# A change to a kernel

A Trainium2 kernel in raw Bass. Each change is traced through the code before it is run; then its result is given, and at the end why.

## The inputs

From the reference program:

~~~python
kernel_name = 'mk_adaln_attn_ffn_d2_seqx_r8_0fa919'
~~~

The reference program's inputs, by name, type and shape:

~~~text
x: float32 [16, 128, 128]
cond_8: float32 [16, 8]
L0_cond_skill_gate: float32 [8, 128, 512]
L0_cond_skill_up: float32 [8, 128, 512]
L0_cond_skill_down: float32 [8, 512, 128]
L0_cond_shared_gate: float32 [128, 512]
L0_cond_shared_up: float32 [128, 512]
L0_cond_shared_down: float32 [512, 128]
L0_attn_key_in: float32 [256, 4, 128]
L0_attn_value_in: float32 [256, 4, 128]
L0_attn_ln_g: float32 [128]
L0_attn_ln_b: float32 [128]
L0_attn_Wu: float32 [256, 128]
L0_attn_bu: float32 [256]
L0_attn_Wv: float32 [256, 128]
L0_attn_bv: float32 [256]
L0_attn_Wb: float32 [128, 128]
L0_attn_bb: float32 [128]
L0_attn_qqw: float32 [128]
L0_attn_qqb: float32 [128]
L0_attn_qkw: float32 [128]
L0_attn_qkb: float32 [128]
L0_attn_lqw: float32 [128]
L0_attn_lqb: float32 [128]
L0_attn_lkw: float32 [128]
L0_attn_lkb: float32 [128]
L0_attn_Wo: float32 [128, 256]
L0_attn_bo: float32 [128]
L0_attn_w_rel: float32 [127]
L0_cond2_W_base: float32 [128, 128]
L0_cond2_b_base: float32 [128]
L0_cond2_As: float32 [8, 16, 128]
L0_cond2_Bs: float32 [8, 128, 16]
L0_ffn_w_gate: float32 [384, 128]
L0_ffn_w_up: float32 [384, 128]
L0_ffn_w_down: float32 [128, 384]
L1_cond_weight: float32 [8, 128, 128]
L1_cond_mask: float32 [128, 128]
L1_cond_bias: float32 [128]
L1_attn_weight_q: float32 [128, 128]
L1_attn_weight_k: float32 [128, 128]
L1_attn_weight_v: float32 [128, 128]
L1_attn_theta: float32 [128]
L1_cond2_W_up: float32 [8, 256, 128]
L1_cond2_b_up: float32 [8, 256]
L1_cond2_W_gate: float32 [8, 256, 128]
L1_cond2_b_gate: float32 [8, 256]
L1_cond2_W_down: float32 [8, 128, 256]
L1_cond2_b_down: float32 [8, 128]
L1_ffn_sim_matrix: float32 [128, 16]
L1_ffn_gates: float32 [16]
L1_ffn_q_proj: float32 [16, 128, 128]
L1_ffn_k_proj: float32 [16, 128, 128]
L1_ffn_v_proj: float32 [16, 128, 128]
L1_ffn_o_proj: float32 [16, 128, 128]
~~~

## The kernel

This version passes the check below. Parts that the changes do not touch are left out, as marked.

~~~python
from contextlib import ExitStack
import numpy as np
import concourse.bass as bass
from concourse import mybir
F32 = mybir.dt.float32
F16 = mybir.dt.float16
BF16 = mybir.dt.bfloat16
I32 = mybir.dt.int32
I16 = mybir.dt.int16
U16 = mybir.dt.uint16
ALU = mybir.AluOpType
ACT = mybir.ActivationFunctionType
X_AX = mybir.AxisListType.X
NB, S, D = 16, 128, 128
N = NB * S
# ... lines 16 to 25 left out
ISC = float(1.0 / np.sqrt(np.float32(D)))
COLS = ["ln_g", "ln_b", "bu0", "bu1", "bb", "bbs", "qqw", "qqb", "qkw", "qkb", "qqws", "qqbs", "qkws",
        "qkbs", "bo", "b_base", "cbias", "theta"]
CI = {n: i for i, n in enumerate(COLS)}
PK0 = {"WuT": (0, 256), "WvT": (256, 512), "WbT": (512, 640), "WbsT": (640, 768), "WoT": (768, 1024),
       "As": (1024, 1152), "BsT": (1152, 1280), "WbaseT": (1280, 1408), "relb": (1408, 1536)}
PK1 = {"ident": (0, 128), "decT": (128, 256), "amask": (256, 384), "cos": (384, 400), "sin": (400, 416),
       "condR": (416, 432), "sim": (432, 448), "iota16": (448, 704), "kmask": (704, 720)}
PK1N = 720
PKA = {"iota8": (0, 128), "gates": (128, 144)}
PK2 = {"WqT": (0, 128), "WkT": (128, 256), "Wv1": (256, 384)}
PASSES = ((0, 0), (0, 1), (1, 0))
SPLIT = ((0, 0), (1, 0), (0, 1))
# ... lines 39 to 45 stand in the diff
    (("quant_mm", 5), ("pttmm", 4)),
    (("gelu", 48), ("base", 4), ("u0", 4), ("u1", 4), ("v", 8), ("lora", 4), ("ff", 24), ("up16", 3), ("o16", 12), ("x3", 4), ("su", 16), ("z_hi", 64)),
# ... lines 48 to 62 stand in the diff
PLACE = {}
for lane in LANES:
    at = 0
    for signal, count in lane:
        PLACE[signal] = (lane[0][0], at)
        at += count
def home(name):
# ... lines 70 to 73 left out
    def wait_ge(self, name, value):
        of, begin = home(name)
        if self.met.get(of, 0) < begin + value:
            self.met[of] = begin + value
            self.e.wait_ge(self.by_home(of), begin + value)
# ... lines 79 to 84 left out
def program(nc, A, out):
    with ExitStack() as ctx:
# ... lines 87 to 89 left out
        def S(name):
            of, begin = home(name)
            assert begin >= newest.get(of, 0), name
            newest[of] = begin
            raised[name] = raised.get(name, 0) + 1
            return by_home(of)
# ... lines 96 to 99 left out
        BK = [ctx.enter_context(nc.psum_tensor(f"bk{i}", [128, 512], F32)) for i in range(8)]
# ... lines 101 to 103 left out
        STG = sb("STG", [128, 2, 1536])
        XT = sb("XT", [128, N])
        X16 = sb("X16", [128, 2, N], F16)
        QT = sb("QT", [128, N])
        WK = sb("WK", [128, 2, 2048])
        PK0T = sb("PK0T", [128, 1536])
# ... lines 110 to 117 left out
        WEFF = sb("WEFF", [128, N])
# ... lines 119 to 145 left out
        def cc(c):
            return slice(512 * c, 512 * c + 512)
        def bb_(b):
            return slice(128 * b, 128 * b + 128)
        def big(j):
            return RA[:, 2048 * j:2048 * j + 2048]
        def four(ap):
            return ap.rearrange("p (b n) -> p b n", b=4)
# ... lines 154 to 197 left out
        ROUTER, EXP_RT = 35, 17
# ... lines 199 to 221 left out
        L16 = QT[:, 0:1024].bitcast(I16)
# ... lines 223 to 226 left out
        S16 = [WK[:, 1, 1024:2048].bitcast(U16), QT[:, 0:1024].bitcast(U16), QT[:, 1024:2048].bitcast(U16)]
        U16Q = [RC[:, 1024 * j:1024 * j + 1024].bitcast(I16) for j in range(3)]
        OH = [[UP[j][:, 1024 * i:1024 * i + 1024].bitcast(F16) for i in range(2)] for j in range(3)]
        pieces = [(0, slice(0, 1024)), (0, slice(1024, 2048)), (1, slice(0, 2048)), (2, slice(0, 2048))]
        def rq(i):
            return RQ[:, i:i + 1]
        C2W = [WEFF[:, CE * i:CE * i + CE] for i in range(2)] + [PK0T[:, CE * i:CE * i + CE] for i in range(2)]
        C2W += [STG[:, i // 2, CE * (i % 2):CE * (i % 2) + CE] for i in range(4)] + [RC[:, CE * i:CE * i + CE] for i in range(8)]
# ... lines 235 to 242 left out
        WR = [WEFF[:, 512 * i:512 * i + 512] for i in range(4)] + [QT[:, 512 * i:512 * i + 512] for i in range(4)]
        WR += [STG[:, i // 3, 512 * (i % 3):512 * (i % 3) + 512] for i in range(6)] + [PK0T[:, 512 * i:512 * i + 512] for i in range(3)]
        WR += [WBOT[:, 512 * i:512 * i + 512] for i in range(4)] + [RC[:, 512 * i:512 * i + 512] for i in range(12)]
# ... lines 246 to 253 left out
        RW = r16(6)
        QP, KP, VS = big(0), big(1), big(2)
        OT16 = big(3).bitcast(F16).rearrange("p (h n) -> p h n", h=2)
        ZB = big(5)
        zf = [ZB[:, 512 * i:512 * i + 512] for i in range(4)]
        ZH = X16[:, :, :].rearrange("p a (r n) -> p r a n", n=512)
        PP = WK[:, 0, :]
# ... lines 261 to 273 stand in the diff
        def tensor(e):
            q = Eng(e, by_home)
            def up(k):
                kind, a, j = order[k]
                u = idx[k]
                if k >= 3:
                    q.wait_ge(*pair_free(k - 3))
                if kind == "sh":
                    q.wait_ge("sh_lo", j // 2 + 1)
                    q.wait_ge("x_lo", a + 1)
                else:
                    q.wait_ge("gu_lo", u - SHARED + 1)
                    q.wait_ge("x_lo", 4)
                for half, bank in enumerate(pair(k)):
                    if kind == "sh":
                        for n, (wp, xp) in enumerate(PASSES):
                            o = wp * 1536 + 384 * j + 128 * half
                            t = e.matmul(bank[:, :], W16[:, o:o + 128], X16[:, xp, cc(a)], start=(n == 0), stop=(n == 2))
                    else:
                        for jj in range(4):
                            o = 512 * half + 128 * jj
                            for n, (wp, xp) in enumerate(PASSES):
                                t = e.matmul(bank[:, bb_(jj)], GU16[:, u % 3, wp, o:o + 128], X16[:, xp, bb_(a)], start=(n == 0), stop=(n == 2))
                t.then_inc(S("up"), 1)
            def down(k):
# ... lines 299 to 302 left out
                if kind == "sh":
# ... lines 304 to 306 left out
                    for n, (wp, xp) in enumerate(PASSES):
                        o = wp * 1536 + 384 * j + 256
                        t = e.matmul(bank[:, :], W16[:, o:o + 128], H16[:, u % 3, xp, :], start=(j == 0 and n == 0), stop=(j == 3 and n == 2), skip_group_check=True)
                else:
# ... lines 311 to 315 left out
                    for jj in range(4):
                        t = e.matmul(bank[:, bb_(a % 4)], w[:, 1024 + 128 * jj:1152 + 128 * jj], hf[u % 3][:, bb_(jj)], start=(j == 0 and jj == 0), stop=(j == 1 and jj == 3), skip_group_check=True)
                t.then_inc(S("down"), 1)
            def mean(c, bank):
                q.wait_ge("const", 2)
                q.wait_ge("q", c + 1)
                e.matmul(bank[:, :], ONESK[:, :], QT[:, cc(c)], start=True, stop=True).then_inc(S("mean"), 1)
# ... lines 323 to 341 left out
            def weff(c):
# ... lines 343 to 345 left out
                e.matmul(BK[2 + c % 2][:, :], pk0("As"), BSC[:, cc(c)], start=True, stop=True).then_inc(S("weffmm"), 1)
# ... lines 347 to 465 left out
            def zmm(c):
                q.wait_ge("x3", c + 1)
                q.wait_ge("ret_a", 1)
                q.wait_ge(*(("z", c) if c else ("x2", 1)))
                e.matmul(BK[0][:, :], ATT[:, 2, :], X3[:, cc(c)], start=True, stop=True).then_inc(S("zmm"), 1)
            def vvmm(c):
                q.wait_ge("x3", c + 1)
                q.wait_ge(*(("vv", c) if c else ("x2", 2)))
# ... lines 474 to 476 left out
            def ppmm(c):
                q.wait_ge("z", c + 1)
                q.wait_ge(*(("pp", c) if c else ("x2", 3)))
# ... lines 480 to 482 left out
            def x4mm(c):
                q.wait_ge("vv", c + 1)
                q.wait_ge("pp", c + 1)
                q.wait_ge(*(("x4", c) if c else ("x2", 4)))
# ... lines 487 to 489 left out
            def mlp_up(b):
                q.wait_ge(f"c2w{b}", 16)
                q.wait_ge("x4", b // 4 + 1)
                q.wait_ge(*(("hid", 2 * (b - 1)) if b >= 2 else ("x2", 4)))
# ... lines 494 to 496 left out
            def mlp_down(b):
# ... lines 498 to 502 left out
                t.then_inc(S("mlp_down"), 1)
# ... lines 504 to 518 left out
            for b in range(4, 18):
# ... lines 520 to 524 left out
                if b == 15:
                    q.wait_ge("w2", 2)
                    q.wait_ge("vv", 4)
                    for i in range(4):
                        t = e.matmul(BK[1][0:32, bb_(i)], W2[:, i, :], ID16, start=True, stop=True)
                    t.then_inc(S("turn0"), 1)
            def spread_weights(e1):
                q.wait_ge("sel", 16)
                q.wait_ge("wt16", 1)
                q.wait_ge(*(("weighed", e1 - 1) if e1 >= 2 else ("hid", 32)))
                e.matmul(BK[6 + e1 % 2][:, :], SEL[:, bb_(e1)], WT16, start=True, stop=True).then_inc(S("spread"), 1)
            def product(n):
                c, e1 = n // 16, n % 16
                q.wait_ge("zlo", n + 1)
                q.wait_ge("p16", 8)
                if e1 == 0:
                    q.wait_ge("router", ROUTER)
                for m in range(2):
                    if e1 == 0 and c:
                        q.wait_ge(*(("k_out", c) if m else ("qv_out", 2 * c - 1)))
                    for i, (wp, xp) in enumerate(SPLIT):
                        wo = (m * 16 + e1) * 128
                        t = e.matmul(BK[m][:, :], P16[:, wp, wo:wo + 128], ZH[:, n % 4, xp, :], start=(e1 == 0 and i == 0), stop=(e1 == 15 and i == 2))
                    if e1 == 15:
                        t.then_inc(S("qkvmm"), 1)
                if e1 == 0 and c:
                    q.wait_ge("qv_out", 2 * c)
                wo = (32 + e1) * 128
                for b in range(4):
                    for i, (wp, xp) in enumerate(SPLIT):
                        t = e.matmul(BK[2][:, bb_(b)], ZH[:, n % 4, xp, bb_(b)], P16[:, wp, wo:wo + 128], start=(e1 == 0 and b == 0 and i == 0), stop=(e1 == 15 and b == 3 and i == 2), skip_group_check=True)
                if e1 == 15:
                    t.then_inc(S("qkvmm"), 1)
                else:
                    t.then_inc(S("prod_q"), 1)
            def attend(c, i):
                if i == 0:
                    q.wait_ge("qv_out", 2 * c + 1)
                    q.wait_ge("k_out", c + 1)
                    q.wait_ge(*(("ot_lo", c) if c else ("wts", 3)))
                    for b in range(4):
# ... lines 566 to 574 stand in the diff
                    q.wait_ge("ptt", c + 1)
                    q.wait_ge("qv_out", 2 * c + 2)
                    for b in range(4):
# ... lines 578 to 584 stand in the diff
            def output(n):
                c, b, g = groups[n]
                q.wait_ge("ot_lo", c + 1)
                q.wait_ge(*(("acc", 4 * (n - 2)) if n >= 3 else ("wts", 3)))
                for i, (wp, xp) in enumerate(PASSES):
                    t = e.matmul(bank_o(n)[:, :], OT16[:, xp, bb_(4 * c + b)], P16[:, wp, 6144 + 512 * g:6656 + 512 * g], start=(i == 0), stop=(i == 2))
                t.then_inc(S("prod_o"), 1)
            n = 0
            spread_weights(0)
            for k in range(STEPS):
# ... lines 595 to 598 left out
                if k == TURN:
                    for c in (1, 2, 3):
                        q.wait_ge("router", 2 * ROUTER)
                        q.wait_ge("x5", 4)
                        for i in range(4):
                            t = e.transpose(BK[2 + c][0:16, bb_(i)], RW[:, 4 * c + i, :], pk1("ident"))
                        t.then_inc(S("turnw"), 1)
                if LAG <= k < NI + LAG:
                    product(k - LAG)
                if k in attention:
                    attend(*attention[k])
# ... lines 610 to 615 stand in the diff
            e.dma_start(COL[:, :], A["cols"]).then_inc(S("col"), 16)
            e.dma_start(C2B[:, :, :], A["c2b"]).then_inc(S("c2b"), 16)
            e.dma_start(BV[:, :], A["bv"]).then_inc(S("bv"), 16)
            def x_hi(c):
                q.wait_ge(("x0", "x1in", "x2in", "x3in")[c], 16)
                e.activation(X16[:, 0, cc(c)], XT[:, cc(c)], ACT.Copy).then_inc(S("x_hi"), 1)
            def sh_hi(h):
                q.wait_ge(f"sh{h}", 16)
                o = 768 * h
                e.activation(W16[:, o:o + 768], SHW[:, o:o + 768], ACT.Copy, scale=WS).then_inc(S("sh_hi"), 1)
            def gu_hi(u):
# ... lines 627 to 630 left out
                e.activation(GU16[:, u % 3, 0, :], w[:, 0:1024], ACT.Copy, scale=WS).then_inc(S("gu_hi"), 1)
            sh_hi(0)
            x_hi(0)
            q.wait_ge("route", EXP_IN)
            e.activation(sl8(5), sl8(4), ACT.Exp).then_inc(S("route_exp"), 1)
            e.activation(sm(5), sm(4), ACT.Exp).then_inc(S("route_exp"), 1)
            q.wait_ge("theta0", 1)
            e.activation(QS[:, 1:2], QS[:, 0:1], ACT.Exp).then_inc(S("theta"), 1)
            sh_hi(1)
            x_hi(1)
            for k in range(NU + 3):
                if k in idx:
# ... lines 643 to 648 left out
                    e.activation(ge[u % 3], pair(k)[0][:, :], ACT.Gelu_apprx_tanh, scale=1.0 / WS).then_inc(S("gelu"), 1)
                elif k < NU and order[k][0] == "mean":
                    c = order[k][1]
                    q.wait_ge("cent", c + 1)
                    e.activation(SQ[:, cc(c)], QT[:, cc(c)], ACT.Square).then_inc(S("sq"), 1)
                if k - 1 in idx and idx[k - 1] < SHARED:
                    u = idx[k - 1]
                    q.wait_ge("gated", u + 1)
                    if u >= 3:
                        q.wait_ge("down", u - 2)
                    e.activation(H16[:, u % 3, 0, :], hf[u % 3], ACT.Copy).then_inc(S("h_hi"), 1)
                if k < 2:
                    x_hi(2 + k)
                if k == 23:
                    q.wait_ge("pk0", 16)
                    e.activation(AW16[:, 0, :], PK0T[:, 0:640], ACT.Copy, scale=AS).then_inc(S("aw_hi"), 1)
                if k - 3 in idx and order[k - 3][0] == "sh" and order[k - 3][2] == 3:
                    g = order[k - 3][1]
                    q.wait_ge("down", idx[k - 3] + 1)
                    e.activation(QT[:, cc(g)], BK[6 + g % 2][:, :], ACT.Copy, scale=1.0 / WS).then_inc(S("q_sh"), 1)
            q.wait_ge("cent", 4)
            e.activation(SQ[:, cc(3)], QT[:, cc(3)], ACT.Square).then_inc(S("sq"), 1)
# ... lines 671 to 673 left out
            for c in range(4):
                q.wait_ge("xg", c + 1)
                q.wait_ge("weff", 4)
                e.activation(XH[:, 0, cc(c)], dT[:, cc(c)], ACT.Identity, bias=col("ln_b")).then_inc(S("xn_hi"), 1)
            for _, b, dst, name in PROJ:
                for c in range(4):
                    q.wait_ge(name + "mm", c + 1)
                    e.activation(dst[:, cc(c)], BK[4 + c][:, :], ACT.Silu, bias=col(b), scale=1.0 / AS).then_inc(S(name), 1)
                if name == "base":
                    for i in range(3):
                        q.wait_ge("fwt", i + 1)
                        rows = BK[i][:, 0:384].rearrange("p (k n) -> p k n", k=3)
                        e.activation(FW16[:, 0, 3 * i:3 * i + 3, :], rows, ACT.Copy, scale=WS).then_inc(S("fw_hi"), 1)
                    q.wait_ge("ret_amm", 1)
                    e.activation(ATT[:, 2, :], BK[6][:, 0:128], ACT.Copy).then_inc(S("ret_a"), 1)
            for t2 in range(8):
                q.wait_ge("vmm", t2 + 1)
                q.wait_ge("var", 4)
                e.activation(VT[:, 2 * t2:2 * t2 + 2, :], BK[t2 % 4][:, :].rearrange("p (t f) -> p t f", t=2), ACT.Silu, scale=1.0 / AS).then_inc(S("v"), 1)
            def wbot(o):
                q.wait_ge("wbotmm", o + 1)
                q.wait_ge("sin", 32)
                e.activation(WBOT[:, :].rearrange("p (b o j) -> p b o j", b=16, o=8)[:, :, o, :],
                             BK[o % 2][:, 0:256].rearrange("p (b j) -> p b j", b=16), ACT.Copy).then_inc(S("wbot"), 1)
            for o in range(8):
                wbot(o)
            for c in range(4):
                q.wait_ge("loramm", c + 1)
                q.wait_ge("k", 4)
                e.activation(LT[:, cc(c)], BK[c][:, :], ACT.Identity, bias=col("b_base")).then_inc(S("lora"), 1)
            for c in range(4):
                q.wait_ge("quant", Q_STEPS[0])
                q.wait_ge("x1", 4)
                e.activation(L16[:, cc(c)], LT[:, cc(c)], ACT.Identity, scale=rq(0)).then_inc(S("l16"), 1)
            q.wait_ge("ffs", 1)
            for p in range(24):
                wi, j, c = p // 12, p // 4 % 3, p % 4
                q.wait_ge("ffmm", p + 1)
                e.activation((UP, GT)[wi][j][:, cc(c)], BK[p % 7][:, :], ACT.Identity, scale=SLW).then_inc(S("ff"), 1)
            q.wait_ge("pka", 16)
            e.activation(SIG, pka("gates"), ACT.Sigmoid).then_inc(S("sig_gates"), 1)
            for i, (j, h) in enumerate(pieces):
                q.wait_ge("gate16", i + 1)
                e.activation(GT[j][:, h], G16[j][:, h], ACT.Sigmoid, scale=QS[:, 61:62]).then_inc(S("sigmoid"), 1)
                q.wait_ge("sigmoid", i + 1)
                q.wait_ge("l_lo", 4)
                e.activation(S16[j][:, h], GT[j][:, h], ACT.Copy, scale=65536.0).then_inc(S("sig16"), 1)
            for j in range(3):
                q.wait_ge("quant", Q_STEPS[2])
                e.activation(U16Q[j], UP[j], ACT.Identity, scale=rq(2)).then_inc(S("up16"), 1)
            for i, (j, h) in enumerate(pieces):
                if i:
                    q.wait_ge("quant", Q_STEPS[3])
                    e.activation(G16[j][:, h], GT[j][:, h], ACT.Identity, scale=rq(3)).then_inc(S("gated16"), 1)
            for j in range(3):
                for c in range(4):
                    q.wait_ge("quant", Q_STEPS[4])
                    e.activation(G16[j][:, cc(c)], GT[j][:, cc(c)], ACT.Identity, scale=rq(0)).then_inc(S("o16"), 1)
            def x3(c):
                q.wait_ge("x3mm", c + 1)
                e.activation(X3[:, cc(c)], BK[4 + c % 2][:, :], ACT.Identity, bias=col("cbias")).then_inc(S("x3"), 1)
            def z(c):
                q.wait_ge("zmm", c + 1)
                e.activation(ZT[:, cc(c)], BK[0][:, :], ACT.Copy).then_inc(S("z"), 1)
            def vv(c):
                q.wait_ge("vvmm", c + 1)
                e.activation(VV[:, cc(c)], BK[1][:, :], ACT.Copy).then_inc(S("vv"), 1)
            def su(b):
                q.wait_ge("mlp_up", b + 1)
                q.wait_ge("route", BIASES)
                q.wait_ge("o_lo", 12)
                if b >= 3:
                    q.wait_ge("hid", 2 * (b - 2))
                for i in range(2):
                    t = e.activation(SU[b % 3][:, bb_(i)], BK[6 + b % 2][:, bb_(i)], ACT.Silu, bias=BSEL[:, i, b:b + 1])
                t.then_inc(S("su"), 1)
            def x5(c):
                q.wait_ge("mlp_down", 4 * c + 4)
                for i in range(4):
                    b = 4 * c + i
                    t = e.activation(X5[:, bb_(b)], BK[4 + c % 2][:, bb_(i)], ACT.Identity, bias=BSEL[:, 4, b:b + 1])
# ... lines 755 to 758 left out
            def router_exp(c0, c1):
                q.wait_ge("router", ROUTER + EXP_RT if c0 else EXP_RT)
                e.activation(RW[:, 4 * c0:4 * c1, :], RW[:, 4 * c0:4 * c1, :], ACT.Exp).then_inc(S("rt_exp"), 1)
# ... lines 762 to 764 left out
            for b in range(5, 20):
                if b < 16:
                    su(b)
                if b in (6, 10, 14, 18):
                    x5((b - 6) // 4)
                if b == 11:
                    router_exp(0, 1)
# ... lines 772 to 777 stand in the diff
                    q.wait_ge("weighed", k + 1)
                    q.wait_ge("p16", 8)
                    if k >= 4:
                        c, e1 = (k - 4) // 16, (k - 4) % 16
                        q.wait_ge(*(("prod_q", 15 * c + e1 + 1) if e1 < 15 else ("qkvmm", 3 * c + 3)))
                    e.activation(ZH[:, r, 0, :], zf[r], ACT.Copy).then_inc(S("z_hi"), 1)
                if k == 6:
                    router_exp(1, 4)
                if k == SEND:
                    for c in (1, 2, 3):
                        q.wait_ge("turnw", c)
                        e.activation(WTS[:, 512 * c - 512:512 * c], BK[2 + c][0:16, :], ACT.Copy).then_inc(S("wts"), 1)
# ... lines 790 to 797 stand in the diff
                    elif i == 3:
# ... lines 799 to 816 stand in the diff
            tt, ts, stt, red = e.tensor_tensor, e.tensor_scalar, e.scalar_tensor_tensor, e.tensor_reduce
            def then(chain):
                q.wait_ge(chain.name, chain.n)
            def over8(ap):
                return ap.unsqueeze(2).to_broadcast([128, 16, 8])
            def first_max(lg, m, eq, ix, oh):
                red(m, lg, X_AX, ALU.max).then_inc(route.next(), 1)
# ... lines 824 to 828 left out
                red(ix, eq, X_AX, ALU.min).then_inc(route.next(), 1)
# ... lines 830 to 837 left out
            stt(sl8(2), sl8(1), NEG, CONDB[:, :, :], ALU.mult, ALU.add).then_inc(route.next(), 1)
            then(route)
            first_max(sl8(2), sm(2), sl8(0), sm(3), sl8(3))
            ts(SM[:, 1:4:2, :], SM[:, 1:4:2, :], -92.0, -99.0, ALU.min, ALU.max).then_inc(route.next(), 1)
            then(route)
            ts(EIX[:, :, :], SM[:, 1:4:2, :], 99.0, 128.0, ALU.add, ALU.mult).then_inc(route.next(), 1)
# ... lines 844 to 847 left out
            def x_lo(c):
                q.wait_ge("x_hi", c + 1)
                tt(X16[:, 1, cc(c)], XT[:, cc(c)], X16[:, 0, cc(c)], ALU.subtract).then_inc(S("x_lo"), 1)
            def sh_lo(h):
                q.wait_ge("sh_hi", h + 1)
                o = 768 * h
                stt(W16[:, 1536 + o:2304 + o], SHW[:, o:o + 768], WS, W16[:, o:o + 768], ALU.mult, ALU.subtract).then_inc(S("sh_lo"), 1)
            def gu_lo(u):
                q.wait_ge("gu_hi", u - SHARED + 1)
                stt(GU16[:, u % 3, 1, :], slot(u)[0][:, 0:1024], WS, GU16[:, u % 3, 0, :], ALU.mult, ALU.subtract).then_inc(S("gu_lo"), 1)
            sh_lo(0)
            x_lo(0)
            q.wait_ge("col", 16)
            ts(QS[:, 0:1], col("theta"), 0.0, None, ALU.mult).then_inc(S("theta0"), 1)
            sh_lo(1)
            x_lo(1)
            def routing():
                q.wait_ge("route_exp", 2)
                red(sm(6), sl8(5), X_AX, ALU.add).then_inc(route.next(), 1)
                yield
                then(route)
                e.reciprocal(sm(7), sm(6)).then_inc(route.next(), 1)
# ... lines 870 to 874 left out
                tt(sm(9), sm(7), sm(8), ALU.add).then_inc(route.next(), 1)
                yield
                then(route)
                e.reciprocal(sm(9), sm(9)).then_inc(route.next(), 1)
# ... lines 879 to 883 left out
                ts(SM[:, 12:14, :], SM[:, 10:12, :], 1.0 / 12, None, ALU.mult).then_inc(route.next(), 1)
                yield
                then(route)
                stt(SM[:, 10:12, :], SM[:, 10:12, :], 1.0 - 1.0 / 12, SM[:, 12:14, :], ALU.mult, ALU.add).then_inc(route.next(), 1)
                yield
                then(route)
                ts(WCOL[:, :, :], SM[:, 10:12, :], 1.0 / WS, None, ALU.mult).then_inc(route.next(), 1)
                assert route.n == WEIGHTS
                yield
                for k in range(5):
                    q.wait_ge("chosen", k + 1)
                    red(BSEL[:, k, :], sl8(6 + k), X_AX, ALU.add).then_inc(route.next(), 1)
# ... lines 896 to 905 left out
            def prep_attn():
                q.wait_ge("aw_hi", 1)
                stt(AW16[:, 1, :], PK0T[:, 0:640], AS, AW16[:, 0, :], ALU.mult, ALU.subtract).then_inc(prep.next(), 1)
                assert prep.n == PREP["aw"]
            def prep_fw(part):
                if part == 0:
                    q.wait_ge("fw", 16)
                    red(FB, fw3, X_AX, ALU.max, apply_absolute_value=True).then_inc(prep.next(), 1)
# ... lines 914 to 1092 left out
            quant = Steps(S, "quant")
# ... lines 1094 to 1171 left out
            def pp(c):
# ... lines 1173 to 1183 left out
            rt = Steps(S, "router")
            def router(c0, c1):
                bank = BK[3 if c0 else 0]
                sl = slice(4 * c0, 4 * c1)
# ... lines 1188 to 1201 left out
                for _ in range(3):
# ... lines 1203 to 1206 left out
                    stt(rm, rm, -0.5, sq, ALU.mult, ALU.mult).then_inc(rt.next(), 1)
                    yield
                    then(rt)
                    stt(nr, rm, 1.5, nr, ALU.add, ALU.mult).then_inc(rt.next(), 1)
                    yield
                then(rt)
                ts(nr, nr, 1e12, None, ALU.min).then_inc(rt.next(), 1)
# ... lines 1214 to 1221 left out
                for src, m, ix, oh in ((L, m1, j1, O1), (L2, m2, j2, O2)):
                    if src is L2:
                        then(rt)
                        stt(L2, O1, NEG, L, ALU.mult, ALU.add).then_inc(rt.next(), 1)
                        yield
                    then(rt)
                    red(m, src, X_AX, ALU.max).then_inc(rt.next(), 1)
                    yield
                    if src is L:
                        then(rt)
                        ts(rm, m1, 0.0, None, ALU.max).then_inc(rt.next(), 1)
                        yield
                        then(rt)
                        stt(GA, L, 0.0, b16(rm), ALU.max, ALU.subtract).then_inc(rt.next(), 1)
# ... lines 1236 to 1244 left out
                    red(ix, EQ, X_AX, ALU.min).then_inc(rt.next(), 1)
# ... lines 1246 to 1250 left out
                ts(inn, m1, 0.0, None, ALU.is_le).then_inc(rt.next(), 1)
                yield
                then(rt)
                tt(O1, O1, O2, ALU.add).then_inc(rt.next(), 1)
# ... lines 1255 to 1259 left out
                stt(HD, L, 0.0, O1, ALU.is_gt, ALU.add).then_inc(rt.next(), 1)
# ... lines 1261 to 1266 left out
                red(su1, GA, X_AX, ALU.add).then_inc(rt.next(), 1)
                yield
                then(rt)
                e.reciprocal(su1, su1).then_inc(rt.next(), 1)
# ... lines 1271 to 1273 left out
                assert rt.n == (2 * ROUTER if c0 else ROUTER)
                yield
            for job, n in ((pp, 0), (x4, 0), (pp, 1), (x4, 1), (pp, 2), (hid, 0), (x4, 2), (hid, 1), (pp, 3), (hid, 2), (x4, 3), (hid, 3)):
                job(n)
            first = router(0, 1)
# ... lines 1279 to 1287 left out
            ts(W2[:, :, 0:16], w0, 2048.0, None, ALU.mult).then_inc(S("w2"), 1)
            q.wait_ge("w2", 1)
            stt(W2[:, :, 16:32], w0, 2048.0, W2[:, :, 0:16], ALU.mult, ALU.subtract).then_inc(S("w2"), 1)
            def lower(n):
                q.wait_ge("z_hi", n + 1)
                tt(ZH[:, n % 4, 1, :], zf[n % 4], ZH[:, n % 4, 0, :], ALU.subtract).then_inc(S("zlo"), 1)
            def gather(n):
                c, b, g = groups[n]
                t_ = 4 * c + b
                q.wait_ge("prod_o", n + 1)
                q.wait_ge("turned", c + 1)
                q.wait_ge("rw", c + 1)
                for i in range(4):
                    e1 = 4 * g + i
# ... lines 1302 to 1307 stand in the diff
                if k < NI:
                    c, e1 = k // 16, k % 16
                    if c:
                        q.wait_ge(f"wr{8 * (c % 2) + e1 // 2}", 64 if c == 3 else 32)
                    else:
                        q.wait_ge("spread", e1 + 1)
                    q.wait_ge("x5", c + 1)
                    if k >= 4:
                        q.wait_ge("z_hi", k - 3)
                        q.wait_ge("zlo", k - 3)
                    tt(zf[k % 4], X5[:, cc(c)], WR[16 * (c % 2) + e1] if c else BK[6 + e1 % 2][:, :], ALU.mult).then_inc(S("weighed"), 1)
                if 0 < k <= NI:
                    lower(k - 1)
                if k >= 3:
# ... lines 1322 to 1340 stand in the diff
                    c = (k - LAG) // 16
                    q.wait_ge("qkvmm", 3 * c + 2)
                    e.tensor_copy(KP[:, cc(c)], BK[1][:, :]).then_inc(S("k_out"), 1)
# ... lines 1344 to 1349 stand in the diff
            q.wait_ge("c2b", 16)
            for k in range(5):
                e.tensor_tensor(sl8(6 + k), sl8(1), C2B[:, k, :].unsqueeze(1).to_broadcast([128, 16, 8]), ALU.mult).then_inc(S("chosen"), 1)
            q.wait_ge("l1w", 16)
            q.wait_ge("l1m", 16)
            e.tensor_tensor(L1W, L1W, L1M, ALU.mult).then_inc(S("l1p"), 1)
            q.wait_ge("pk1", 16)
            q.wait_ge("col", 16)
            cosT, sinT = pk1("cos"), pk1("sin")
            for i, n in enumerate(("qq", "qk")):
# ... lines 1360 to 1365 left out
                e.tensor_tensor(ROPE[:, o + 2, :], ROPE[:, o + 2, :], ROPE[:, o + 3, :], ALU.add).then_inc(S("rope"), 1)
            q.wait_ge("pk0", 16)
            e.tensor_tensor(ATT[:, 0, :], pk0("relb"), pk1("amask"), ALU.add).then_inc(S("relm"), 1)
            q.wait_ge("rope", 10)
            q.wait_ge("down", UNITS)
            q.wait_ge("q", 4)
            for c in range(4):
                q.wait_ge("base", c + 1)
                for l in range(4 * c, 4 * c + 4):
                    for o, dst in ((0, QQ), (4, QK)):
                        e.tensor_scalar(dst[:, bb_(l)], BASE[:, bb_(l)], ROPE[:, o, l:l + 1], ROPE[:, o + 2, l:l + 1], ALU.mult, ALU.add).then_inc(S("cos"), 1)
# ... lines 1377 to 1380 left out
            for i in range(8):
                src = XF[:, 1024 * (i % 2):1024 * (i % 2) + 1024]
                q.wait_ge(*(("l_lo", 4) if i < 4 else ("o_lo", 12)))
# ... lines 1384 to 1388 left out
        def sync(e):
# ... lines 1390 to 1392 left out
            e.dma_start(XT[:, cc(0)], A["xT"][:, cc(0)]).then_inc(S("x0"), 16)
            e.dma_start(SHW[:, 768:1536], A["w0"][:, 768:1536]).then_inc(S("sh1"), 16)
            for c in range(1, 4):
                e.dma_start(XT[:, cc(c)], A["xT"][:, cc(c)]).then_inc(S(f"x{c}in"), 16)
# ... lines 1397 to 1403 left out
            def fetch(u):
                n = u - SHARED
                to, sem, _ = slot(u)
                if n >= NS:
                    q.wait_ge("down", u - NS + 1)
# ... lines 1409 to 1412 left out
            e.dma_start(PK0T[:, :], A["pk0"]).then_inc(S("pk0"), 16)
# ... lines 1414 to 1424 left out
            def halve(i):
                q.wait_ge(*(("p16", i - 1) if i >= 2 else ("l16", 4)))
                e.dma_start(XF[:, 1024 * (i % 2):1024 * (i % 2) + 1024], A["w2"][:, 1024 * i:1024 * i + 1024]).then_inc(S(f"w2_{i % 2}"), 16)
            def chosen(b):
                e.dma_start(C2W[b], A["w1"][bass.ds(row[b, 0], 128), :]).then_inc(S(f"c2w{b}"), 16)
            q.wait_ge("down", UNITS)
# ... lines 1431 to 1434 left out
            for b in (0, 1, 2, 3, 8, 9, 10, 11):
                q.wait_ge(*(("ffs", 3) if b < 4 else ("ot_ff", 4)))
# ... lines 1437 to 1439 left out
            q.wait_ge("x2", 4)
            e.dma_start(SEL, A["sel"]).then_inc(S("sel"), 16)
            q.wait_ge("wts", 3)
            e.dma_start(wd.ap(), WTS).then_inc(S("wst"), 16)
            def spread(c, e1):
                row = bass.AP(tensor=wd, offset=e1 * 1536 + 512 * (c - 1), ap=[[0, 128], [1, 512]])
                e.dma_start(WR[16 * (c % 2) + e1], row).then_inc(S(f"wr{8 * (c % 2) + e1 // 2}"), 16)
            q.wait_ge("wst", 16)
            q.wait_ge("mlp_down", 16)
            for c in (1, 2):
                for e1 in range(16):
                    spread(c, e1)
# ... lines 1452 to 1462 stand in the diff
        block = ctx.enter_context(nc.Block())
        block.sync(sync)
        block.gpsimd(gpsimd)
        block.scalar(scalar)
        block.vector(vector)
        block.tensor(tensor)
# ... lines 1469 to 1471 left out
def layout(i):
    f = np.float32
    g = {k: np.asarray(v) for k, v in i.items()}
    A = {}
    A["xT"] = g["x"].reshape(N, D).T
    A["condB"] = np.broadcast_to(g["cond_8"][None], (128, 16, 8))
    def moe(gate, up, down):
        parts = [gate.reshape(128, 4, 128), up.reshape(128, 4, 128), down.reshape(4, 128, 128).transpose(1, 0, 2)]
# ... lines 1480 to 1538 left out
    A = {k[3:]: nc.dram_tensor(k, v.shape, mybir.dt.from_np(v.dtype), kind="ExternalInput").ap() for k, v in arrays.items()}
# ... lines 1540 to 1543 left out
~~~

## The check

Each version is built for the chip and then run in the instruction-level simulator with its race detector on. The run must end, and the outputs must be finite and agree with the reference within bounds. A version can fail by a data race, a semaphore race, a deadlock, NaN or inf, wrong values, a read of memory that it has not written, or a refusal by the build. The simulator fills memory that was never written with NaN and refuses most reads of bytes that still belong to an earlier tile.

## Change 1, to the kernel above

~~~diff
--- before.py
+++ after.py
@@ -39,7 +39,7 @@
 LANES = [
     (("up", 48), ("basemm", 4), ("u0mm", 4), ("u1mm", 4), ("vmm", 8), ("kmm", 4), ("gmm", 8), ("womm", 4), ("loramm", 4),
      ("ffmm", 24), ("ffdown", 12), ("x3mm", 4), ("mlp_up", 16), ("prod_q", 60)),
-    (("down", 48), ("weffmm", 4), ("fwt", 3), ("ret_amm", 1), ("wbotmm", 8), ("zmm", 4), ("mlp_down", 16), ("prod_o", 64)),
+    (("down", 48), ("weffmm", 4), ("fwt", 3), ("ret_amm", 1), ("wbotmm", 8), ("zmm", 4), ("mlp_down", 16), ("prod_o", 48), ("tile", 4)),
     (("mean", 4), ("rstd", 4), ("vvmm", 4), ("turn0", 1), ("qkvmm", 12)),
     (("varmm", 4), ("ppmm", 4), ("logits", 4), ("turnw", 3), ("scores", 4)),
     (("x4mm", 4), ("spread", 16), ("xtmm", 4)),
@@ -48,15 +48,15 @@
     (("h_hi", 16), ("norm_sqrt", 1), ("fw_hi", 3), ("ret_a", 1), ("wbot", 8), ("l16", 4), ("sig_gates", 1), ("sigmoid", 4), ("gated16", 3), ("z", 4), ("x5", 4), ("qv_out", 8)),
     (("aw_hi", 1), ("xn_hi", 4), ("sig16", 4), ("vv", 4), ("sqr", 4), ("exp", 16)),
     (("route_exp", 2), ("theta", 1), ("q_sh", 4), ("sq", 4), ("rt_exp", 2), ("ptt", 4)),
-    (("x_hi", 4), ("wt16", 1), ("wts", 3), ("ot_hi", 4)),
+    (("x_hi", 4), ("wt16", 1), ("wts", 3), ("ot_hi", 3)),
     (("gated", 48), ("weff", 4), ("diag", 4), ("fw_lo", 3), ("sin", 32), ("k", 4), ("g", 8), ("x1", 4), ("l_max", 4), ("l_lo", 4),
-     ("ff_max", 24), ("gate16", 4), ("gated_ff", 4), ("ot_ff", 4), ("o_lo", 12), ("x2", 4), ("pp", 4), ("w2", 2), ("weighed", 64)),
+     ("ff_max", 24), ("gate16", 4), ("gated_ff", 4), ("ot_ff", 4), ("o_lo", 12), ("x2", 4), ("pp", 4), ("w2", 2), ("weighed", 64), ("zw", 16)),
     (("h_lo", 16), ("xg", 4), ("kadd", 4), ("l_hi", 4), ("g2_max", 4), ("gated16_0", 1), ("o_max", 4), ("o_hi", 12), ("x4", 4), ("zlo", 64)),
     (("q", 4), ("norm0", 1), ("xn", 4), ("sn", 1), ("part_max", 5), ("rs", 4)),
     (("cent", 4), ("root", 6), ("whole_max", 5), ("nm", 8)),
     (("const", 2), ("sh_lo", 2), ("sim_sq", 1), ("ffs", 4), ("k_out", 4)),
-    (("x_lo", 4), ("xq", 4), ("quant", 12), ("ot_lo", 4)),
-    (("route", 29), ("router", 70), ("rw", 4)),
+    (("x_lo", 4), ("xq", 4), ("quant", 12), ("ot_lo", 3)),
+    (("route", 29), ("router", 70), ("rw", 3), ("done", 4)),
     (("chosen", 5), ("l1p", 1), ("relm", 1), ("cos", 32), ("p16", 8)),
     (("rope", 10), ("p16_hi", 8)),
 ]
@@ -261,13 +261,17 @@
         PTT = X5
         NM, SS, RS = (sm(31 + i) for i in range(3))
         NI, LAG = 64, 3
-        attention = {16 * c + LAG + 16 + d: (c, i) for c in range(4) for i, d in enumerate((0, 2, 4, 1))}
+        attention = {16 * c + LAG + 16 + d: (c, i) for c in range(3) for i, d in enumerate((0, 2, 4, 1))}
+        attention[60] = (3, 3)
         plan = {}
-        for c in range(4):
+        for c in range(3):
             for n in range(16):
                 plan.setdefault(16 * c + LAG + 21 + n, []).append((c, n // 4, n % 4))
-        STEPS = max(plan) + 2
+        STEPS = NI + LAG
         groups = [x for k in sorted(plan) for x in plan[k]]
+        WO = WEFF[:, :]
+        ZW = [ZB[:, 512 * i:512 * i + 512] for i in range(4)] + [QT[:, 512 * i:512 * i + 512] for i in range(4)]
+        ZW += [STG[:, i // 3, 512 * (i % 3):512 * (i % 3) + 512] for i in range(6)] + [PK0T[:, 512 * i:512 * i + 512] for i in range(2)]
         TURN, SEND = 11, 12
         def bank_o(n):
             return BK[(3, 6, 7)[n % 3]]
@@ -566,9 +570,9 @@
                         t = e.matmul(BK[4][:, bb_(b)], QP[:, bb_(4 * c + b)], KP[:, bb_(4 * c + b)], start=True, stop=True)
                     t.then_inc(S("scores"), 1)
                 elif i == 1:
-                    q.wait_ge("exp", 4 * c + 4)
                     q.wait_ge("turned", c + 1)
                     for b in range(4):
+                        q.wait_ge("exp", 4 * c + (b + 1 if c == 3 else 4))
                         t = e.transpose(BK[5][:, bb_(b)], PP[:, bb_(4 * c + b)], pk1("ident"))
                     t.then_inc(S("pttmm"), 1)
                 elif i == 2:
@@ -578,7 +582,7 @@
                         t = e.matmul(BK[4][:, bb_(b)], VS[:, bb_(4 * c + b)], PTT[:, bb_(4 * c + b)], start=True, stop=True)
                     t.then_inc(S("otmm"), 1)
                 else:
-                    q.wait_ge(*(("ptt", c) if c else ("wts", 3)))
+                    q.wait_ge(*((("ptt", c), ("wts", 3))[c == 0]))
                     for b in range(4):
                         t = e.transpose(BK[5][:, bb_(b)], XT[:, bb_(4 * c + b)], pk1("ident"))
                     t.then_inc(S("xtmm"), 1)
@@ -610,6 +614,25 @@
                 for _ in plan.get(k, ()):
                     output(n)
                     n += 1
+            attend(3, 0)
+            for n in (43, 44, 45):
+                output(n)
+            attend(3, 1)
+            attend(3, 2)
+            def weighed_output(e1, b):
+                q.wait_ge("zw", e1 + 1)
+                q.wait_ge("wo", 16)
+                q.wait_ge("qv_out", 7)
+                return e.matmul(BK[0][:, bb_(b)], ZW[e1][:, bb_(b)], WO[:, bb_(e1)], start=(e1 == 0 and b == 0), stop=(e1 == 15), skip_group_check=True)
+            for e1 in range(12):
+                for b in range(4):
+                    weighed_output(e1, b)
+                if e1 in (2, 5):
+                    output(46 + (e1 == 5))
+            for b in range(4):
+                for e1 in range(12, 16):
+                    t = weighed_output(e1, b)
+                t.then_inc(S("tile"), 1)
         def scalar(e):
             q = Eng(e, by_home)
             e.dma_start(PKAT[:, :], A["pka"]).then_inc(S("pka"), 16)
@@ -772,6 +795,15 @@
                 if b == 16:
                     q.wait_ge("turn0", 1)
                     e.activation(WT16, BK[1][0:32, :], ACT.Copy).then_inc(S("wt16"), 1)
+            def softmax(c):
+                q.wait_ge("nm", 2 * c + 2)
+                q.wait_ge("router", 2 * ROUTER)
+                for b in range(4 * c, 4 * c + 4):
+                    e.activation(PP[:, bb_(b)], BK[4][:, bb_(b - 4 * c)], ACT.Exp, bias=NM[:, b:b + 1], scale=ISC,
+                                 accum_out=SS[:, b:b + 1]).then_inc(S("exp"), 1)
+            def ptt(c):
+                q.wait_ge("pttmm", c + 1)
+                e.activation(PTT[:, cc(c)], BK[5][:, :], ACT.Copy).then_inc(S("ptt"), 1)
             for k in range(STEPS):
                 if k < NI:
                     r = k % 4
@@ -790,8 +822,7 @@
                 if k - 1 in attention:
                     c, i = attention[k - 1]
                     if i == 1:
-                        q.wait_ge("pttmm", c + 1)
-                        e.activation(PTT[:, cc(c)], BK[5][:, :], ACT.Copy).then_inc(S("ptt"), 1)
+                        ptt(c)
                     elif i == 2:
                         q.wait_ge("otmm", c + 1)
                         e.activation(OT16[:, 0, cc(c)], BK[4][:, :], ACT.Copy).then_inc(S("ot_hi"), 1)
@@ -799,18 +830,15 @@
                         q.wait_ge("xtmm", c + 1)
                         e.activation(XT[:, cc(c)], BK[5][:, :], ACT.Copy).then_inc(S("turned"), 1)
                 if k in attention and attention[k][1] == 0:
-                    c = attention[k][0]
-                    q.wait_ge("nm", 2 * c + 2)
-                    q.wait_ge("router", 2 * ROUTER)
-                    for b in range(4 * c, 4 * c + 4):
-                        e.activation(PP[:, bb_(b)], BK[4][:, bb_(b - 4 * c)], ACT.Exp, bias=NM[:, b:b + 1], scale=ISC,
-                                     accum_out=SS[:, b:b + 1]).then_inc(S("exp"), 1)
+                    softmax(attention[k][0])
                 if k >= LAG and k < NI + LAG and (k - LAG) % 16 == 15:
                     c = (k - LAG) // 16
                     q.wait_ge("qkvmm", 3 * c + 1)
                     e.activation(QP[:, cc(c)], BK[0][:, :], ACT.Copy).then_inc(S("qv_out"), 1)
                     q.wait_ge("qkvmm", 3 * c + 3)
                     e.activation(VS[:, cc(c)], BK[2][:, :], ACT.Copy).then_inc(S("qv_out"), 1)
+            softmax(3)
+            ptt(3)
         def vector(e):
             q = Eng(e, by_home)
             route, prep, root = Steps(S, "route"), Steps(S, "prep"), Steps(S, "root")
@@ -1302,6 +1330,16 @@
                     if g or i:
                         q.wait_ge("acc", 4 * n + i)
                     stt(XT[:, bb_(t_)], bank_o(n)[:, bb_(i)], RW[:, t_, e1:e1 + 1], XT[:, bb_(t_)], ALU.mult, ALU.add).then_inc(S("acc"), 1)
+            def negative_max(c):
+                sl = slice(4 * c, 4 * c + 4)
+                q.wait_ge("scores", c + 1)
+                red(NM[:, sl], four(BK[4][:, :]), X_AX, ALU.max).then_inc(S("nm"), 1)
+                q.wait_ge("nm", 2 * c + 1)
+                ts(NM[:, sl], NM[:, sl], -ISC, None, ALU.mult).then_inc(S("nm"), 1)
+            def inverse_sum(c):
+                sl = slice(4 * c, 4 * c + 4)
+                q.wait_ge("exp", 4 * c + 4)
+                e.reciprocal(RS[:, sl], SS[:, sl]).then_inc(S("rs"), 1)
             n = 0
             others = router(1, 4)
             for k in range(STEPS):
@@ -1322,19 +1360,13 @@
                     for _ in range(5):
                         next(others, None)
                 if k in attention and attention[k][1] == 0:
-                    c = attention[k][0]
-                    sl = slice(4 * c, 4 * c + 4)
-                    q.wait_ge("scores", c + 1)
-                    red(NM[:, sl], four(BK[4][:, :]), X_AX, ALU.max).then_inc(S("nm"), 1)
-                    q.wait_ge("nm", 2 * c + 1)
-                    ts(NM[:, sl], NM[:, sl], -ISC, None, ALU.mult).then_inc(S("nm"), 1)
+                    negative_max(attention[k][0])
                 if k - 1 in attention and attention[k - 1][1] == 2:
                     c = attention[k - 1][0]
                     sl = slice(4 * c, 4 * c + 4)
                     q.wait_ge("ot_hi", c + 1)
                     tt(OT16[:, 1, cc(c)], BK[4][:, :], OT16[:, 0, cc(c)], ALU.subtract).then_inc(S("ot_lo"), 1)
-                    q.wait_ge("exp", 4 * c + 4)
-                    e.reciprocal(RS[:, sl], SS[:, sl]).then_inc(S("rs"), 1)
+                    inverse_sum(c)
                     q.wait_ge("rs", c + 1)
                     tt(RW[:, sl, :], RW[:, sl, :], RS[:, sl].unsqueeze(2).to_broadcast([128, 4, 16]), ALU.mult).then_inc(S("rw"), 1)
                 if k >= LAG and k < NI + LAG and (k - LAG) % 16 == 15:
@@ -1344,6 +1376,24 @@
                 for _ in plan.get(k - 1, ()):
                     gather(n)
                     n += 1
+            gather(42)
+            negative_max(3)
+            gather(43)
+            gather(44)
+            inverse_sum(3)
+            for e1 in range(16):
+                q.wait_ge("otmm", 4)
+                q.wait_ge("zlo", NI)
+                q.wait_ge("qkvmm", 12)
+                tt(ZW[e1], BK[4][:, :], WR[16 + e1], ALU.mult).then_inc(S("zw"), 1)
+                if e1 in (1, 4, 7):
+                    gather({1: 45, 4: 46, 7: 47}[e1])
+            for b in range(4):
+                t_ = 12 + b
+                q.wait_ge("tile", b + 1)
+                q.wait_ge("rs", 4)
+                q.wait_ge("turned", 4)
+                stt(XT[:, bb_(t_)], BK[0][:, bb_(b)], RS[:, t_:t_ + 1], XT[:, bb_(t_)], ALU.mult, ALU.add).then_inc(S("done"), 1)
         def gpsimd(e):
             q = Eng(e, by_home)
             q.wait_ge("route", 5)
@@ -1452,11 +1502,12 @@
             for e1 in range(16):
                 q.wait_ge("weighed", 16 + e1 + 1)
                 spread(3, e1)
+            q.wait_ge("weighed", 36)
+            e.dma_start(WO, A["w2"][:, 6144:8192]).then_inc(S("wo"), 16)
             for c in range(4):
                 for b in range(4):
-                    n = groups.index((c, b, 3))
                     t_ = 4 * c + b
-                    q.wait_ge("acc", 4 * n + 4)
+                    q.wait_ge(*(("acc", 4 * groups.index((c, b, 3)) + 4) if c < 3 else ("done", b + 1)))
                     e.dma_start(out[bb_(t_), :], XT[:, bb_(t_)]).then_inc(S(f"out{c}"), 16)
             for c in range(4):
                 q.wait_ge(f"out{c}", 64)
~~~

### Trace

1. Hunks in order.
 - LANES: `prod_o` 64→48 with `("tile", 4)` after it; `ot_hi`, `ot_lo` 4→3; `rw` 4→3 with `("done", 4)`; `("zw", 16)` after `weighed`.
 - Setup: `attention` and `plan` cover c<3, `attention[60] = (3, 3)`, `STEPS = NI + LAG` = 67, `WO` over WEFF, `ZW` over ZB, QT, STG, PK0T.
 - `attend`: per-b `exp` wait for c=3; the `ptt`/`wts` wait is reworded.
 - Tensor tail: `attend(3, 0..2)`, outputs 43..47, 64 `weighed_output` matmuls into BK[0], `tile`.
 - Scalar: `softmax` and `ptt` become helpers, called for c=3 after the loop.
 - Vector: `negative_max`, `inverse_sum`; tail of gathers 42..47, 16 `zw` products, 4 `done` updates.
 - Sync: DMA of `A["w2"][:, 6144:8192]` into WO; the c=3 stores wait on `done`.

2. Do the counts agree? `plan` keys are 16c+24+n, so c=2 covers 56..71. The tensor loop stops at k=66, giving n 0..10 of c=2: 32+11 = 43 outputs, 0..42. The tail issues 43, 44, 45, then 46 and 47: 48 in all. The vector loop uses `plan.get(k - 1)`, up to 65: gathers 0..41; the tail does 42..47. `tile` rises after the last `prod_o`, `zw` after `weighed` 64, `done` after `rw` 3, as `assert begin >= newest.get(of, 0), name` requires. Key 60 is free, since c=2 uses 51, 52, 53, 55. `xtmm` is raised four times. The counts close.

3. Can the tail deadlock? Tensor `attend(3, 0)` needs `qv_out` 7, `k_out` 4 and `ot_lo` 3; the first two come from k=66 on scalar and vector, behind `qkvmm` 10 and 11 of `product(63)`. `output(45)` needs `acc` 4*43 = 172, that is gather 42, which vector does first. `negative_max(3)` needs `scores` 4, issued before the outputs. Gathers 43 and 44 need `prod_o` 44 and 45, issued before `attend(3, 1)`. `inverse_sum(3)` needs `exp` 16 from `softmax(3)`, which needs `nm` 8. `output(46)` follows e1=2, needing `zw` 3 and `acc` 176 (gather 43); gather 46 follows `zw` 5. `output(47)` needs `zw` 6 and `acc` 180 (gather 44); gather 47 follows `zw` 8. No cycle appears.

4. Does the WO load overwrite live rows? WR[0..3] are WEFF, used for even c over DMA, so c=2, at k=32..35. `q.wait_ge("weighed", 36)` covers k=0..35 completed, and each of the products k=32..35 waited for its own `wr` DMA. The tensor reads follow `q.wait_ge("wo", 16)`. Where the `wo` semaphore is made lies in left-out lines.

5. Do the ZW writes hit live bytes? ZW[0..3] are zf[0..3]; `q.wait_ge("zlo", NI)` means every `lower` is done, each after its `z_hi`. ZW[4..15] are WR[4..15], read by vector at k=36..47; those reads are complete, since `z_hi`, and so `zlo`, follows `weighed`. WR[16] is PK0T 1024:1536, apart from ZW[14..15] at 0:1024. WR[16..31] still hold c=3's weights, because `spread(3, e1)` is the last printed writer and vector waited 64 on each pair.

6. Is the arithmetic the same? Formerly each XT tile gained bank × RW, with RW multiplied by RS. Now BK[4] (d by token) is multiplied by row weights from the transposed, unnormalised RW, summed over e1 against WO, then scaled by RS at `done`. WTS is taken at `TURN`/`SEND`, 11 and 12, before any RW scaling. WO column `bb_(e1)` is the old 6144 + 512g + 128i. P16 is used unscaled in QP, VS and `gather`; the lines that make P16 from w2 are left out, so the plain identity is not printed. Each `tt(ZW...)` has one PSUM input and 512 columns, which is legal.

7. Is the BK[0] accumulation sound? The first issued matmul, e1=0 b=0, has start; it clears the bank's written-bits, so b=1..3 of e1=0 overwrite and later ones add, as the Trainium skill's PSUM page states for disjoint columns. Only one start is issued. The old contents are safe through `q.wait_ge("qv_out", 7)`.

8. Are BK[4] and BK[5] safe? BK[5] transposes for c=3 wait for `turned` 4, the last reader. The second write of BK[4] follows `ptt` 4, hence `exp` 16 and the `nm` reads. `zw` waits `otmm` 4. PTT overlays X5 cc(3), but `ptt(3)` runs after all `z_hi`, hence after `weighed` 64. While vector reads BK[4], tensor writes BK[0], BK[6] and BK[7] only.

9. Who touches BK[0] at the end? Tensor:
 `for b in range(4): for e1 in range(12, 16): t = weighed_output(e1, b)` then `t.then_inc(S("tile"), 1)`.
 BK[0] is a [128, 512] F32 tensor, exactly one 2 KiB bank per partition. Trip b=0 writes columns 0:128 and raises `tile` to 1. Tensor goes straight on to b=1, e1=12, columns 128:256; its waits (`zw` 13, `wo`, `qv_out`) were met already, so Eng emits none. Vector at b=0 waits `tile` 1, `rs` 4, `turned` 4, all satisfied, then runs `stt(XT[:, bb_(t_)], BK[0][:, bb_(b)], ...)`. Vector has nothing left before it: its last `zw` is a precondition of the b=0 e1=15 matmul, and gather 47 came at e1=7.

10. Does anything order that read against the b=1 matmuls? The columns are disjoint and the written bytes of tile 0 are final, so no byte is shared. But the partitions are all 128 and the bank is the same. Tensor has no wait on `done`, and the vector read of b=0 needs only `tile` 1, not 4. The Trainium skill's PSUM page says a TensorE write and a VectorE read in one bank and quadrant at once raise a collision even at disjoint columns, and that guarding must go by bank, not address. The same pair repeats at b=1 against b=2 and b=2 against b=3. Only the last read, at `tile` 4, is free of it.

11. Do the neighbouring reads have this shape? `gather` reads `bank_o(n)` after the whole `output(n)` finished, and the next writer of that bank waits `acc` for all four. `product` raises `qkvmm` at the end of each bank. `x5` reads after four `mlp_down`. BK[0] in the tail is the printed place where a bank is handed over by quarters while its writer continues.

12. Weighing: counts, waits, aliases and values close on the printed lines, apart from the left-out P16 lines and the creation of `wo`. The open fault is the unordered tensor write and vector read of BK[0], which is likely on every schedule because vector is idle at `tile` 1 and twelve matmuls follow. The forecast is a PSUM bank conflict, with the reservation that a check by bytes alone would see none.

Verdict before the run: it fails with a data race (chance of passing: 42 in 100).

### Result

The version failed with a data race.

~~~text
PsumBankConflict: PSUM bank conflict (core 0): DVE READ(bk0) and the earlier PE WRITE(bk0) both use PSUM bank 0, partitions 0-31, and nothing orders them: the earlier instruction is PE instruction #3022 and engine DVE is only synchronized with PE instructions through #3012.
Prior Instruction I-6772 :  PE Matmult out=[dt.float32@bk0_set+384:[[512, 128], [1, 128]]] in=[dt.float32@WEFF_set+1664:[[2048, 128], [1, 128]], dt.float32@STG_set+2944:[[3072, 128], [1, 128]]] start_tensor_calc=False stop_tensor_calc=False tile_size=(128, 128) tile_position=(0, 0) 
Current Instruction I-3247 : DVE TensorScalarPtr wait:S[turned]>=4 out=[dt.float32@XT_set+1536:[[2048, 128], [1, 128]]] in=[dt.float32@bk0_set:[[512, 128], [1, 128]], dt.float32@SM_set+540:[[640, 128], [1, 1]], dt.float32@XT_set+1536:[[2048, 128], [1, 128]]] op0=AluOpType.mult reverse0=False op1=AluOpType.add reverse1=False apply_transpose=False is_tensor_scalar_addr=False is_scalar_tensor_tensor=True is_tensor_tensor_scan=False negate_second_output=False  update:S[route]++1
~~~

## Trying a fix

Steps 9 and 10 found it. DVE, I-3247, reads columns 0:128 of `bk0`, synchronized only through PE #3012, the e1=15 matmul of b=0. PE #3022, I-6772, is b=3, e1=13: column 384, `WEFF` 1664 = 13*128. The first read must wait for `tile` 4; other printed bank handovers are whole.

~~~diff
--- before.py
+++ after.py
@@ -1391,5 +1391,5 @@
             for b in range(4):
                 t_ = 12 + b
-                q.wait_ge("tile", b + 1)
+                q.wait_ge("tile", 4)
                 q.wait_ge("rs", 4)
                 q.wait_ge("turned", 4)
~~~

`tile` 4 is raised by the last matmul into `BK[0]`, so all four vector reads follow every tensor write there. Tensor waits for nothing from these reads, so no cycle arises, and the count of four signals stays as `LANES` has it. The weighted sums, the `done` updates and the separate stores stay too. The remaining risk is a value error or a fault in the last stores, which the stopped run had not reached. Chance of passing: 91 in 100.

The patched version passed the check.

The pass confirms that nothing else trips the check, including the last stores, which the stopped run had not reached; the patched version was not run on a chip. "The first read must wait for `tile` 4" is too strict: each later block's matmuls could instead wait on `done` for the block before, or the tiles could use separate banks with finished readers. The patch cures the fault and gives up the overlap of the first three `done` updates with later matmuls. Its other figures recount.

## Why change 1 failed

The deciding rule is on the Trainium skill's PSUM page: two engines conflict per bank and 32-partition quadrant, whatever the columns. Before the change each tile's outputs filled a whole `bank_o(n)`, `gather` read it only after `prod_o`, and the bank's next output waited on `acc`.

By that page an overlap on a chip raises `PSUM_COLLISION` and can return wrong data, so a chip is harmed too; not run.

The trace in hindsight. Steps 9 and 10 decided it; the reported pair is b=0 against b=3, a wider case of the neighbouring pairs that they name.

One step is false. Step 8 says that while vector reads BK[4], tensor writes "BK[0], BK[6] and BK[7] only". `negative_max(3)` also reads BK[4], and `output(45)`, which may run then, writes BK[3] (45 % 3 = 0). That is harmless.

The doubts resting on left-out lines, the contents of P16 (step 6) and the making of `wo` (step 4), are settled in the simulator by the patched version, which keeps both.

To carry over. When a change releases a PSUM bank to a reader column block by column block, check that the matmuls still to come target another bank or other 32-partition quadrants, or wait for that read, or that the read waits for them; disjoint columns do not help.
